# A change to a kernel

A Trainium2 kernel in raw Bass. Each change is traced through the code before it is run; then its result is given, and at the end why.

## The inputs

From the reference program:

~~~python
kernel_name = 'mk_flamingo_gated_d2_seqx_r4_308b7f'
~~~

The reference program's inputs, by name, type and shape:

~~~text
x: float32 [4, 512, 512]
ctx_1024: float32 [4, 512, 256]
fside_BxSx2_0: float32 [4, 512, 2]
g_xattn: float32 [2]
g_ffn: float32 [2]
L0_xattn_in_proj_w: float32 [512, 256]
L0_xattn_conv_w: float32 [512, 1, 4]
L0_xattn_conv_b: float32 [512]
L0_xattn_x_proj_w: float32 [48, 512]
L0_xattn_dt_proj_w: float32 [512, 16]
L0_xattn_dt_proj_b: float32 [512]
L0_xattn_A_log: float32 [512, 16]
L0_xattn_D: float32 [512]
L0_ffn_gate_w: float32 [512, 16]
L0_ffn_expert_bias: float32 [16]
L0_ffn_shared_gate_w: float32 [512, 256]
L0_ffn_shared_up_w: float32 [512, 256]
L0_ffn_shared_down_w: float32 [256, 512]
L0_ffn_experts_gate_up: float32 [16, 512, 512]
L0_ffn_experts_down: float32 [16, 256, 512]
L1_xattn_Wq: float32 [512, 512]
L1_xattn_Wkv: float32 [256, 1024]
L1_xattn_Wout: float32 [512, 512]
L1_xattn_bout: float32 [512]
L1_ffn_w1: float32 [2048, 512]
L1_ffn_w2: float32 [512, 2048]
~~~

## The kernel

This version passes the check below. Parts that the changes do not touch are left out, as marked.

~~~python
from contextlib import ExitStack
import numpy as np
import concourse.bass as bass
from concourse import mybir
F32 = mybir.dt.float32
BF16 = mybir.dt.bfloat16
I32 = mybir.dt.int32
U32 = mybir.dt.uint32
U8 = mybir.dt.uint8
ALU = mybir.AluOpType
ACT = mybir.ActivationFunctionType
AX = mybir.AxisListType
P = 128
B, L, D = 4, 512, 512
# ... lines 15 to 17 left out
TB = L // P
KD = D // P
KC = DC // P
E4 = D // P
NS = 16
R = 16
EPS = 1e-5
# ... lines 25 to 39 stand in the diff
        def sem(name):
            return ctx.enter_context(nc.semaphore("m_" + name))
        ctxT = sb("ctxT", [P, 2, KC, L])
        w_in = sb("w_in", [P, KC, D])
        w_xp = sb("w_xp", [P, E4, RX])
        w_dt = sb("w_dt", [R, D])
        conv_w = sb("conv_w", [P, E4, 4])
        conv_b = sb("conv_b", [P, E4])
        dt_b = sb("dt_b", [P, E4])
        negA = sb("negA", [P, G8 * PAIRS])
# ... lines 50 to 56 left out
        conv = sb("conv", [P, E4, L])
        u = sb("u", [P, E4, L])
        xdbl = sb("xdbl", [RX, L])
        ee = sb("ee", [P, 2, L])
# ... lines 61 to 67 stand in the diff
        dt2 = sb("dt2", [P, G8, L])
        C2 = sb("C2", [P, RC, L])
        dA = sb("dA", [P, RA, L])
        hs = sb("hs", [P, RH, 2, L])
        gate = sb("gate", [P, TB, L])
        ty = sb("ty", [P, E4, L])
        py = [ctx.enter_context(nc.psum_tensor(f"m_y{i}", [P, L], F32)) for i in range(E4)]
# ... lines 75 to 81 stand in the diff
        s_cst = sem("c_stored")
        s_d2 = [sem(f"dt_doubled{i}") for i in range(E4)]
        s_ln = sem("ln_steps")
        s_sd = sem("ln_std")
# ... lines 86 to 95 left out
        s_btc = sem("b_turned_copied")
        s_dtp = sem("dt_product")
        s_abs = sem("dt_abs")
        s_rel = sem("dt_relu")
        s_e = sem("exp_neg_abs")
        s_l = sem("ln1p")
        s_q = sem("series_steps")
        s_dt = sem("dt_ready")
        s_dtu = sem("dtu_ready")
# ... lines 105 to 110 stand in the diff
        s_hc = sem("output_terms")
        s_y = sem("summed")
        s_y0 = sem("sum_started")
        s_g = sem("gated")
        s_t = sem("y_turned")
        s_add = sem("added")
        block = ctx.enter_context(nc.Block())
        def where(J):
            return J // SLOTS, J % SLOTS // E4, J % E4
        def bank(p, et):
            return first[et] if p == 0 else pm
        @block.sync
        def _(sp):
            def load_ctx(p):
                if p >= 2:
# ... lines 126 to 140 stand in the diff
            def store_c(p):
                sp.wait_ge(s_xdc, p + 1)
                sp.dma_start(c_dram[p], xdbl[C0:C0 + NS, :]).then_inc(s_cst, 16)
                sp.wait_ge(s_cst, 16 * (p + 1))
            def load_c(N):
                p, q = N // PAIRS, N % PAIRS
                if N >= RC:
                    sp.wait_ge(s_hc, E4 * (N - RC + 1))
                for i in range(2):
                    sp.dma_start(C2[64 * i:64 * i + 64, N % RC],
                                 c_dram[p:p + 1, 2 * q + i, :].partition_broadcast(64)).then_inc(s_c[N % RC], 16)
            def double(p, et):
                sp.wait_ge(s_dt, E4 * p + et + 1)
                if p >= 1:
                    sp.wait_ge(s_dA, 2 * (SLOTS * p - E4 + et + 1))
# ... lines 156 to 160 left out
            for N in range(RC):
                load_c(N)
            for et in range(E4):
                double(0, et)
            for b in range(B):
                if b + 2 < B:
                    load_ctx(b + 2)
                for q in range(RC, PAIRS):
                    load_c(b * PAIRS + q)
                if b + 1 < B:
                    store_c(b + 1)
                    N = (b + 1) * PAIRS
                    load_c(N)
                    load_c(N + 1)
                    double(b + 1, 0)
                    double(b + 1, 1)
                    load_c(N + 2)
# ... lines 178 to 190 stand in the diff
                pool.tensor_tensor(hs[:, J % RH], hs[:, J % RH],
# ... lines 192 to 199 stand in the diff
                    act.wait_ge(s_dtu, E4 * p)
                    act.wait_ge(s_xd, p)
                for et in range(E4):
                    act.wait_ge(s_cv, 4 * (E4 * p + et + 1))
                    act.activation(u[:, et], conv[:, et], ACT.Silu, bias=conv_b[:, et:et + 1]).then_inc(s_u, 1)
            def gates(b):
# ... lines 206 to 209 left out
                for t in range(TB):
                    n = b * TB + t
                    act.activation(gate[:, t], x_sb[:, n], ACT.Silu, scale=rstd[:, n:n + 1],
                                   bias=nmr[:, n:n + 1]).then_inc(s_gate, 1)
            def copy_xdbl(p):
# ... lines 215 to 217 left out
                    act.wait_ge(s_dtp, E4 * p)
                    act.wait_ge(s_bt, p)
                act.activation(xdbl[:], (py[0] if p == 0 else pm)[0:RX, :], ACT.Copy).then_inc(s_xdc, 1)
# ... lines 221 to 227 stand in the diff
                m = E4 * p + et
# ... lines 229 to 234 stand in the diff
                z = bank(p, et)
# ... lines 236 to 248 stand in the diff
                p, n, tb = N // PAIRS, N % PAIRS * 2 + k // TB, k % TB
# ... lines 250 to 262 stand in the diff
                if q == 0:
                    act.wait_ge(s_d2[et], 64 * (b + 1))
                for h in range(2):
                    j, g = 2 * J + h, 2 * et + h
                    if j >= RA:
                        act.wait_ge(s_scan, j - RA + 1)
                    act.activation(dA[:, j % RA], dt2[:, g], ACT.Exp,
                                   scale=negA[:, g * PAIRS + q:g * PAIRS + q + 1]).then_inc(s_dA, 1)
            silu(0)
            act.preload_act_table_set("natural_log_exp_and_others")
            copy_xdbl(0)
            copy_b(0)
            for et in range(E4):
# ... lines 276 to 283 stand in the diff
            for J in range(LAST):
                b, s, N, et = J // SLOTS, J % SLOTS, J // E4, J % E4
                p = b + 1
# ... lines 287 to 293 stand in the diff
                if s == 5:
                    if p < B:
                        silu(p)
                    gates(b)
                    act.preload_act_table_set("natural_log_exp_and_others")
                if p < B:
                    if s == 8:
# ... lines 301 to 312 stand in the diff
                dve.tensor_scalar(diagD[:, et], ident[:], Dcol[:, et:et + 1], None, ALU.mult).then_inc(s_diag, 1)
            def convolve(p, et):
                m = E4 * p + et
                z = bank(p, et)
# ... lines 317 to 354 stand in the diff
                dve.wait_ge(s_dbu, j + 1)
                if J >= RH and h == 0:
                    dve.wait_ge(s_y, J - RH + 1)
                dve.tensor_tensor_scan(hs[:, J % RH, h], dA[:, j % RA], pd[j % RD][:], 0.0, ALU.mult, ALU.add)\
                    .then_inc(s_scan, 1)
            def gate_sum(b, et):
                dve.wait_ge(s_gate, TB * b + et + 1)
                dve.wait_ge(s_y, SLOTS * (b + 1) - E4 + et + 1)
# ... lines 363 to 365 left out
            def add(b, et):
                dve.wait_ge(s_t, E4 * b + et + 1)
                xv = x_sb[:, b * TB:(b + 1) * TB, et * P:(et + 1) * P]
                dve.scalar_tensor_tensor(xv, (first[et] if b == B - 1 else pm)[:].rearrange("p (t c) -> p t c", t=TB),
                                         tg[:, 0:1], xv, ALU.mult, ALU.add).then_inc(s_add, 1)
            def variances():
                dve.wait_ge(s_xld, 16)
                for t in range(NT):
                    dve.bn_stats(stats[:, t], x_sb[:, t]).then_inc(s_ln, 1)
# ... lines 375 to 378 left out
                dve.tensor_scalar(rstd[:], mv[:, :, 1], EPS, None, ALU.add).then_inc(s_ln, 1)
            def ln_columns():
                dve.wait_ge(s_sd, 1)
# ... lines 382 to 394 stand in the diff
                scan(J, 0)
                scan(J, 1)
                if b >= 1 and s < E4:
                    gate_sum(b - 1, s)
                if p < B and 1 <= s <= E4:
# ... lines 400 to 416 stand in the diff
                if p == 1 and et == 0:
                    pe.wait_ge(s_dttc, 1)
                if p >= 1 and et >= 1:
                    pe.wait_ge(s_cv, 4 * (E4 * p + et))
                if p >= 3 and et == 0:
                    pe.wait_ge(s_add, E4 * (p - 2))
                for k in range(KC):
                    last = pe.matmul(bank(p, et)[:], w_in[:, k, et * P:(et + 1) * P], ctxT[:, p % 2, k],
# ... lines 425 to 430 stand in the diff
                        pe.wait_ge(s_cv, 4 * E4 * (p + 1))
                    last = pe.matmul((py[0] if p == 0 else pm)[0:RX, :], w_xp[:, et], u[:, et], start=(et == 0),
                                     stop=(et == E4 - 1), skip_group_check=True)
# ... lines 434 to 439 stand in the diff
                                        xdbl[:, t * P:(t + 1) * P], ident[0:RX, 0:RX])
                last.then_inc(s_bt, 1)
            def dt_product(p, et):
                if p == 0:
                    pe.wait_ge(s_cv, 4 * (et + 1))
# ... lines 445 to 469 stand in the diff
                    last = pe.transpose(pd[j % RD][:, t * P:(t + 1) * P], dBuT[:, N % 2, t, g], ident[:])
                last.then_inc(s_dbu, 1)
            def sums(J):
                b, q, et = where(J)
# ... lines 474 to 478 left out
                pe.wait_ge(s_hc, J + 1)
                for h in range(2):
                    last = pe.matmul(py[et][64 * h:64 * h + 64, :], fold[:], hs[:, J % RH, h], start=False, stop=True,
                                     skip_group_check=True, tile_position=(0, 64 * h))
                last.then_inc(s_y, 1)
            def turn(b, et):
                pe.wait_ge(s_g, E4 * b + et + 1)
                if b < B - 1:
                    if et == 0 and b + 2 < B:
                        pe.wait_ge(s_dttc, E4 * (b + 3))
                    if et >= 1:
                        pe.wait_ge(s_add, E4 * b + et)
                z = first[et] if b == B - 1 else pm
                if b == B - 1 and et == 0:
                    pe.wait_ge(s_add, E4 * b)
                for t in range(TB):
                    last = pe.transpose(z[:, t * P:(t + 1) * P], ty[:, et, t * P:(t + 1) * P], ident[:])
                last.then_inc(s_t, 1)
# ... lines 497 to 500 left out
            for et in range(E4):
                dt_product(0, et)
            for et in range(E4):
                turn_dtu(0, et)
            pe.wait_ge(s_diag, E4)
            pe.wait_ge(s_dttc, E4)
            turn_inputs(0, 0)
            turn_inputs(0, 1)
            for J in range(LAST):
                b, s = J // SLOTS, J % SLOTS
                p = b + 1
                if J + 1 < LAST:
                    turn_inputs(J + 1, 0)
                if J >= 2:
                    sums(J - 2)
                if J + 1 < LAST:
                    turn_inputs(J + 1, 1)
                if p < B:
                    if s < E4:
                        project(p, s)
                    if s == 6:
                        project_u(p, (0, 1))
                    if s == 7:
# ... lines 524 to 535 stand in the diff
            for et in range(E4):
                turn(B - 1, et)
NE = 16
F = 256
KF = F // P
ST = 2 * NT + NE - 1
RING = 4
def moe(nc, x_sb, ident, tg, a, xg_dram, yg_dram, s_zero, v_dram):
    with ExitStack() as ctx:
        def sb(name, shape, dt=F32):
            return ctx.enter_context(nc.sbuf_tensor("e_" + name, shape, dt))
        def sem(name):
            return ctx.enter_context(nc.semaphore("e_" + name))
# ... lines 549 to 555 left out
        bias = sb("bias", [P, NE])
# ... lines 557 to 600 left out
        s_w = sem("weights_loaded")
# ... lines 602 to 632 left out
        block = ctx.enter_context(nc.Block())
        @block.sync
        def _(sp):
            sp.dma_start(w_gate[:], a["gate_w"].rearrange("(k p) e -> p k e", p=P)).then_inc(s_w, 16)
            sp.dma_start(bias[:], a["ex_bias"].partition_broadcast(P)).then_inc(s_w, 16)
            sp.dma_start(iota[:], a["iota"].partition_broadcast(P)).then_inc(s_w, 16)
# ... lines 639 to 647 left out
            def ready(r, turn):
                sp.wait_ge(s_wl[r], turn * 32)
# ... lines 650 to 673 left out
        def _(pool):
            pool.wait_ge(s_slot, 1)
            pool.wait_ge(s_zero, 32)
# ... lines 677 to 704 left out
        def _(act):
# ... lines 706 to 720 left out
            def tile(j, par, more=True):
                act.wait_ge(s_xt, NT + 1 + j)
                act.wait_ge(s_gu, NT + j - 1)
                act.activation(xgT[:, par], pxt[par][:], ACT.Copy).then_inc(s_xtc, 1)
# ... lines 725 to 744 left out
            for t in range(NT):
# ... lines 746 to 748 left out
                act.activation(va[:, t % 2, :, 0:HD], pxt[t % 2][:].rearrange("p k c -> p (k c)")
                               .rearrange("p (h d) -> p h d", h=NH), ACT.Copy).then_inc(s_vc, 1)
        @block.vector
        def _(dve):
            for t in range(NT):
                dve.bn_stats(stats[:, t], x_sb[:, t]).then_inc(s_ln, 1)
# ... lines 755 to 758 left out
            dve.tensor_scalar(rstd[:], mv[:, :, 1], EPS, None, ALU.add).then_inc(s_ln, 1)
# ... lines 760 to 804 left out
            dve.tensor_scalar(ends[:], cnt[:, 1], float(NT), None, ALU.add).then_inc(s_ej, 1)
# ... lines 806 to 861 left out
            for t in range(NT):
                dve.wait_ge(s_gat[t % 2], 32 * (t // 2 + 1))
                for k in range(2):
                    if k == 1:
                        dve.wait_ge(s_cmb, 2 * t + 1)
                    dve.scalar_tensor_tensor(x_sb[:, t], yk[:, t % 2, k], wk[:, k, t:t + 1], x_sb[:, t],
                                             ALU.mult, ALU.add).then_inc(s_cmb, 1)
# ... lines 869 to 875 left out
        def _(pe):
# ... lines 877 to 893 left out
            def turn(n, par):
                pe.wait_ge(s_hm, n + 1)
                if not (isinstance(n, int) and n < 2):
                    pe.wait_ge(s_htc, n)
                for k in range(KF):
                    last = pe.transpose(pht[:, 2 * par + k], hm[:, par, k * P:(k + 1) * P], ident[:])
                last.then_inc(s_ht, 1)
# ... lines 901 to 980 left out
def attention_inputs(nc, x_sb, ident, a, qk_dram):
    ITEMS = 2 * KD
    N = B * ITEMS
    with ExitStack() as ctx:
        def sb(name, shape, dt=F32):
            return ctx.enter_context(nc.sbuf_tensor("q_" + name, shape, dt))
        def sem(name):
            return ctx.enter_context(nc.semaphore("q_" + name))
# ... lines 989 to 1008 left out
        parts = sb("parts", [P, 4, 3, L], BF16)
# ... lines 1010 to 1013 left out
        s_w = sem("weights_loaded")
# ... lines 1015 to 1035 left out
        block = ctx.enter_context(nc.Block())
# ... lines 1037 to 1039 left out
        def _(sp):
            sp.dma_start(posT[:], a["posT"]).then_inc(s_w0, 16)
            sp.dma_start(freq[:], a["freq"]).then_inc(s_w0, 16)
            sp.dma_start(swap[:], a["swap"]).then_inc(s_w0, 16)
            sp.dma_start(sign[:], a["sign"]).then_inc(s_w0, 16)
            sp.dma_start(ctxT[:], a["ctxT"].rearrange("(k p) t -> p k t", p=P)).then_inc(s_w, 16)
            sp.dma_start(wk[:], a["wkv"][:, 0:D].rearrange("(k p) e -> p k e", p=P)).then_inc(s_w, 16)
            sp.dma_start(wq[:], a["wq"].rearrange("(k p) e -> p k e", p=P)).then_inc(s_w, 16)
            def store(i, m):
                n = i * ITEMS + m
                sp.wait_ge(s_p3, n + 1)
                dst = qk_dram[m % 2, :, bass.ds(i, 1), m // 2].rearrange("a o p t -> p (a o) t")
                sp.dma_start(dst, parts[:, m % 4]).then_inc(s_ps[m % 4], 16)
            with sp.Fori(0, B) as i:
                for m in range(ITEMS):
                    store(i, m)
            for r in range(4):
                sp.wait_ge(s_ps[r], 16 * N // 4)
# ... lines 1058 to 1072 left out
        def _(pool):
            def steps(i, m):
                if it := at(i, m, 2):
                    n, r = it[0] * ITEMS + it[1], it[1] % 4
                    pool.wait_ge(s_p1, n + 1)
                    if late(n, 4):
                        pool.wait_ge(s_p3, n - 3)
                    pool.tensor_tensor(r1[:, r], qr[:, r], parts[:, r, 0], ALU.subtract).then_inc(s_r1, 1)
                if it := at(i, m, 3):
                    n, r = it[0] * ITEMS + it[1], it[1] % 4
                    pool.wait_ge(s_p2, n + 1)
                    pool.tensor_tensor(parts[:, r, 2], r1[:, r], parts[:, r, 1], ALU.subtract).then_inc(s_p3, 1)
            run(pool, steps, 3)
        @block.scalar
        def _(act):
# ... lines 1088 to 1124 left out
        def _(dve):
# ... lines 1126 to 1173 left out
        def _(pe):
# ... lines 1175 to 1211 left out
def attention(nc, ident, identb, a, qk_dram, v_dram, m_dram, at_dram, wo, bo, w1, s_last):
    RG = 4
    with ExitStack() as ctx:
        def sb(name, shape, dt=F32):
            return ctx.enter_context(nc.sbuf_tensor("a_" + name, shape, dt))
        def sem(name):
            return ctx.enter_context(nc.semaphore("a_" + name))
# ... lines 1219 to 1249 left out
        s_e = sem("exps")
# ... lines 1251 to 1258 left out
        block = ctx.enter_context(nc.Block())
# ... lines 1260 to 1274 left out
        def _(sp):
# ... lines 1276 to 1312 left out
            sp.dma_start(bo[:], a["bo"].partition_broadcast(P)).then_inc(s_last, 16)
# ... lines 1314 to 1316 left out
        def _(pool):
            pool.memset(ks[KR:P, :, :, :], 1.0).then_inc(s_one, 1)
            pool.wait_ge(s_one, 3)
            pool.memset(ones[:], 1.0).then_inc(s_one, 1)
            pool.wait_ge(s_one, 4)
            def repeat(i, r):
                g = no(i, r)
                pool.wait_ge(s_r, g + 1)
                if after(i, r, 2):
                    pool.wait_ge(s_w, g - 1)
                pool.tensor_tensor(rw[:, r % 2], rd[:, r % 2].unsqueeze(3).broadcast_to([P, TB, G4, 32]),
                                   ones[:].rearrange("p (t h c) -> p t h c", t=TB, h=G4), ALU.mult).then_inc(s_rw, 1)
            def step(i, r):
                g, r2 = no(i, r), r % 2
                repeat(i, r)
                pool.wait_ge(s_a, g + 1)
                for j in range(G4):
                    dst = at_dram.rearrange("b (h d) t -> (b h) d t", d=HD)[bass.ds(g * G4 + j, 1)]
                    pool.dma_start(dst.rearrange("o d t -> (o d) t"), an[32 * j:32 * j + HD, r2])\
                        .then_inc(s_o[r2], 16)
            run(pool, step)
            for r2 in range(2):
                pool.wait_ge(s_o[r2], 64 * NG // 2)
        @block.scalar
        def _(act):
            def copy_max(i, r):
# ... lines 1343 to 1346 left out
                act.activation(mT[:, r % 2], pmt[0:3 * G4 * TB], ACT.Copy).then_inc(s_mc, 1)
            def exps(i, r, h):
                g = no(i, r)
                for kt in range(TB):
# ... lines 1351 to 1353 left out
                    act.activation(pr[:, r % 2, h, kt], pst[kt % 2][:], ACT.Exp).then_inc(s_e, 1)
            def copy_values(i, r):
# ... lines 1356 to 1360 left out
                act.activation(aT[:, r % 2], ppv[:], ACT.Copy).then_inc(s_pc, 1)
# ... lines 1362 to 1373 left out
        def _(dve):
# ... lines 1375 to 1427 left out
        def _(pe):
# ... lines 1429 to 1440 left out
            def turn(i, r):
                g = no(i, r)
                pe.wait_ge(s_n, g * 4 + 4)
                if after(i, r, 1):
                    pe.wait_ge(s_mc, g)
                if after(i, r, 4):
                    pe.wait_ge(s_a, g - 3)
                pe.transpose(pmt, m3[:, r % 2].rearrange("p a c -> p (a c)"), identb[:]).then_inc(s_mt, 1)
            def by_key(i, r, h, kt):
# ... lines 1450 to 1452 left out
                if h >= 1 or kt >= 2 or after(i, r, 1):
                    pe.wait_ge(s_e, g * 16 + (h * TB + kt - 1))
                pe.matmul(pst[kt % 2][:], ks[0:KM, ring, h, kt * P:(kt + 1) * P], qs[0:KM, ring, h],
                          start=True, stop=True).then_inc(s_t, 1)
            def values(i, r, kt):
                g, ring = no(i, r), r % RG
                if kt == 0:
                    pe.wait_ge(s_lv[ring], (i + r // RG) * 16 + 16)
                    pe.wait_ge(s_e, g * 16 + 16)
                    if after(i, r, 1):
                        pe.wait_ge(s_pc, g)
                for h in range(G4):
                    last = pe.matmul(ppv[32 * h:32 * h + VW], va[:, ring, kt, h * VW:(h + 1) * VW],
                                     pr[:, r % 2, h, kt], start=(kt == 0), stop=(kt == TB - 1),
                                     tile_position=(0, 32 * h))
                if kt == TB - 1:
                    last.then_inc(s_pv, 1)
# ... lines 1470 to 1515 left out
def attention_out_and_ffn(nc, x_sb, ident, identb, tg, a, wo, bo, w1, s_w, at_dram, out):
    with ExitStack() as ctx:
        def sb(name, shape, dt=F32):
            return ctx.enter_context(nc.sbuf_tensor("f_" + name, shape, dt))
        def sem(name):
            return ctx.enter_context(nc.semaphore("f_" + name))
# ... lines 1522 to 1560 left out
        s_q = sem("weight_rounding")
# ... lines 1562 to 1580 left out
        s_x = sem("x_ready")
# ... lines 1582 to 1584 left out
        block = ctx.enter_context(nc.Block())
# ... lines 1586 to 1598 left out
        def _(sp):
            for b in range(2):
                sp.dma_start(at[:, b], at_dram[b].rearrange("(k p) t -> p k t", p=P)).then_inc(s_at[b], 16)
            sp.dma_start(w2[:], a["w2T"].rearrange("(k p) e -> p k e", p=P)).then_inc(s_w2, 16)
            for b in range(2, B):
                sp.wait_ge(s_po, TB * (b - 1))
                sp.dma_start(at[:, b % 2], at_dram[b].rearrange("(k p) t -> p k t", p=P)).then_inc(s_at[b % 2], 16)
            with sp.Fori(0, NT) as t:
                sp.wait_ge(s_x, t + 1)
                sp.dma_start(out.rearrange("(t p) d -> t p d", p=P)[bass.ds(t, 1)].rearrange("o p d -> (o p) d"),
                             x_sb[:, bass.ds(t, 1), :].rearrange("p o d -> p (o d)")).then_inc(s_o, 16)
            sp.wait_ge(s_o, 16 * NT)
        @block.gpsimd
        def _(pool):
            pool.memset(ones[:], 1.0).then_inc(s_c, 1)
            pool.memset(magic[:, 0:1], MAGIC).then_inc(s_c, 1)
            pool.memset(magic[:, 1:2], -MAGIC).then_inc(s_c, 1)
            pool.wait_ge(s_k, 1)
            for t in range(NT):
                pool.tensor_tensor(x_sb[:, t], x_sb[:, t], bo[:], ALU.add).then_inc(s_xb, 1)
        @block.scalar
        def _(act):
# ... lines 1621 to 1628 left out
            for n, (w, wq) in enumerate(((w1, w1q), (w2, w2q))):
                act.activation(w[:], w[:], ACT.Identity, scale=rms[:, n:n + 1], bias=magic[:, 0:1]).then_inc(s_q, 1)
                act.wait_ge(s_q, 2 * n + 1)
                act.activation(wq[:], w[:], ACT.Sign, bias=magic[:, 1:2]).then_inc(s_q, 1)
# ... lines 1633 to 1636 left out
            def scale(b):
# ... lines 1638 to 1641 left out
            def copy_x(b):
                for t in range(b * TB, (b + 1) * TB):
                    act.wait_ge(s_xt, t + 1)
                    act.activation(xqT[:, :, t * P:(t + 1) * P],
                                   pht[:, KH // 2 * (t % 2):KH // 2 * (t % 2) + KD], ACT.Copy).then_inc(s_xtc, 1)
# ... lines 1647 to 1656 left out
            def step(i, r):
                t, v, u = i * 2 + r, i * 2 + (r - 1), i * 2 + (r - 2)
                if has(i, r, 2):
# ... lines 1660 to 1662 left out
                    act.activation(hqT[:, r], pht[:], ACT.Copy).then_inc(s_htc, 1)
# ... lines 1664 to 1667 left out
                if has(i, r, 0):
                    for c in range(2):
# ... lines 1670 to 1673 left out
                        act.activation(h[:, r, c * 2 * L:(c + 1) * 2 * L], pup[c][:].rearrange("p a l -> p (a l)"),
                                       ACT.Gelu, scale=c1r[:, r:r + 1]).then_inc(s_h, 1)
            run(act, step, 2)
        @block.vector
        def _(dve):
            dve.wait_ge(s_w, 48)
            dve.tensor_scalar(bo[:], bo[:], tg[:, 0:1], None, ALU.mult).then_inc(s_k, 1)
            dve.memset(am[:, NT:NT + 2], 1.0)
            def add(t):
                dve.wait_ge(s_po, t + 1)
                dve.wait_ge(s_xb, t + 1)
                dve.scalar_tensor_tensor(x_sb[:, t], pdn[t % 2][:], tg[:, 0:1], x_sb[:, t], ALU.mult, ALU.add)\
                    .then_inc(s_xa, 1)
            def weight_rms():
# ... lines 1688 to 1693 left out
                dve.tensor_scalar(back[:, 1:2], back[:, 1:2], tg[:, 1:2], None, ALU.mult).then_inc(s_k, 1)
            def variance(b):
                tiles = range(b * TB, (b + 1) * TB)
                dve.wait_ge(s_xa, (b + 1) * TB)
                for t in tiles:
                    dve.bn_stats(stats[:, t], x_sb[:, t]).then_inc(s_ln, 1)
# ... lines 1700 to 1704 left out
                dve.tensor_scalar(rstd[:, cols], mv[:, cols, 1], EPS, None, ALU.add).then_inc(s_ln, 1)
# ... lines 1706 to 1744 left out
            def step(i, r):
# ... lines 1746 to 1754 left out
                if has(i, r, 2):
                    dve.wait_ge(s_dn, u + 1)
                    xt = x_sb[:, bass.ds(u, 1), :].rearrange("p o d -> p (o d)")
                    dve.scalar_tensor_tensor(xt, pdn[r][:], c2[:, r], xt, ALU.mult, ALU.add).then_inc(s_x, 1)
                if has(i, r, 0):
# ... lines 1760 to 1772 left out
                    if has(i, r, 2):
                        dve.wait_ge(s_x, t - 1)
# ... lines 1775 to 1777 left out
        def _(pe):
# ... lines 1779 to 1793 left out
            for t in range(NT):
# ... lines 1795 to 1797 left out
                for k in range(KD):
                    last = pe.transpose(pht[:, KH // 2 * (t % 2) + k], xq[:, t, k * P:(k + 1) * P], identb[:])
                last.then_inc(s_xt, 1)
            pe.wait_ge(s_xtc, NT)
            def step(i, r):
                t, u = i * 2 + r, i * 2 + (r - 2)
                if has(i, r, 2):
# ... lines 1805 to 1807 left out
                    for k in range(KH):
                        last = pe.transpose(pht[:, k], hq[:, r, k * P:(k + 1) * P], identb[:])
# ... lines 1810 to 1820 left out
                if has(i, r, 2):
                    pe.wait_ge(s_htc, u + 1)
                    if has(i, r, 4):
                        pe.wait_ge(s_x, u - 1)
# ... lines 1825 to 1828 left out
def build(nc, a, out):
    def dram(name, shape, dt=F32):
        return nc.dram_tensor(name, shape, dt, kind="Internal").ap()
    c_dram = dram("c_dram", (B, NS, L))
    xg_dram = dram("xg_dram", (ST, P, D))
# ... lines 1834 to 1838 left out
    with ExitStack() as ctx:
        x_sb = ctx.enter_context(nc.sbuf_tensor("x_sb", [P, NT, D], F32))
        ident = ctx.enter_context(nc.sbuf_tensor("ident_sb", [P, P], F32))
# ... lines 1842 to 1864 stand in the diff
            @block.gpsimd
            def _(pool):
                pool.sem_clear(range(s_zero.num + 1, mark.num))
        attention_inputs(nc, x_sb, ident, a, qk_dram)
# ... lines 1869 to 1871 left out
        s_last = ctx.enter_context(nc.semaphore("last_weights_loaded"))
        attention(nc, ident, identb, a, qk_dram, v_dram, m_dram, at_dram, wo, bo, w1, s_last)
        attention_out_and_ffn(nc, x_sb, ident, identb, tg[:, 1:4:2], a, wo, bo, w1, s_last, at_dram, out)
def laid_out(z):
    def cols(v):
        return v.reshape(E4, P).T
    def spaced(v):
        w = np.zeros((D, 96), np.float32)
        w[:, 0:16], w[:, 32:48], w[:, 64:80] = v[:, 0:16], v[:, 16:32], v[:, 32:48]
        return w
    return {
# ... lines 1883 to 1885 left out
        "g_xattn": z["g_xattn"],
        "g_ffn": z["g_ffn"],
        "in_wT": z["L0_xattn_in_proj_w"].T,
        "conv_w": z["L0_xattn_conv_w"],
        "conv_b": cols(z["L0_xattn_conv_b"]),
        "xp_wT": spaced(z["L0_xattn_x_proj_w"].T),
        "dt_wT": z["L0_xattn_dt_proj_w"].T,
        "dt_b": cols(z["L0_xattn_dt_proj_b"]),
# ... lines 1894 to 1909 left out
def constants():
# ... lines 1911 to 1914 left out
    freq = np.zeros((2, P), np.float32)
# ... lines 1916 to 1942 left out
~~~

## The check

Each version is built for the chip and then run in the instruction-level simulator with its race detector on. The run must end, and the outputs must be finite and agree with the reference within bounds. A version can fail by a data race, a semaphore race, a deadlock, NaN or inf, wrong values, a read of memory that it has not written, or a refusal by the build. The simulator fills memory that was never written with NaN and refuses most reads of bytes that still belong to an earlier tile. The race detector takes semaphore waits and drains, with what follows from them, as order. Queue order serves between TensorE's matmuls and transposes, except in the row-tile case below; on another engine it does not order a compute instruction's write after an earlier compute instruction's read, whatever the distance. It also counts as data races, when nothing orders them, two engines on one PSUM bank and 32-partition quadrant, reads included; two matmuls from different row tiles of one tiling mode into one bank and quadrant; and two Pool instructions in which different Q7 cores both read or both write the same 16 partitions, the cores being counted from each operand's start partition. A wait on an engine's compute instruction covers its earlier compute instructions. Most reads of SBUF or PSUM bytes last written under another tensor's name are refused, padding included.

## Change 1, to the kernel above

~~~diff
--- before.py
+++ after.py
@@ -25,15 +25,19 @@
 LN_VAR = 2 * NT + 1
 LN_RSTD = 2 * NT + 2
 LN_READY = 2 * NT + 3
-def mamba(nc, x_sb, ident, tg, a, c_dram, xg_dram, zeros, s_zero):
+def mamba(nc, x_sb, ident, identb, tg, a, c_dram, xg_dram, zeros, s_zero):
     G8 = 2 * E4
     PAIRS = NS // 2
     SLOTS = PAIRS * E4
     LAST = B * SLOTS
     RH, RA, RC, RD = 3, 6, 4, 3
     R0, B0, C0, RX = 0, 32, 64, 96
-    ON_ACT = {0: (0, 1), 1: (2, 3), 2: (4, 5), 3: (6, 7)}
-    NA = sum(len(v) for v in ON_ACT.values())
+    ON_ACT = {0: (0, 1), 1: (2, 3), 2: (4, 5), 3: (6,)}
+    ON_POOL = {2: (7,)}
+    def by_act(N):
+        return 3 + 7 * N
+    def by_pool(N):
+        return 2 + N
     with ExitStack() as ctx:
         def sb(name, shape, dt=F32):
             return ctx.enter_context(nc.sbuf_tensor("m_" + name, shape, dt))
@@ -61,7 +65,6 @@
         ll = sb("ll", [P, 2, L])
         small = sb("small", [P, 2, L], U8)
         dt = sb("dt", [P, E4, L])
-        dtu = sb("dtu", [P, 2, L])
         dtuT = sb("dtuT", [P, 2, TB, D])
         BT = sb("BT", [P, 2, TB, NS])
         dBuT = sb("dBuT", [P, 2, TB, G8, P])
@@ -75,7 +78,10 @@
         pd = [ctx.enter_context(nc.psum_tensor(f"m_d{i}", [P, L], F32)) for i in range(RD)]
         pm = ctx.enter_context(nc.psum_tensor("m_misc", [P, L], F32))
         first = [pm] + pd
-        s_wld = sem("weights_loaded")
+        s_win = sem("w_in_loaded")
+        s_wld = sem("constants_loaded")
+        s_wa = sem("weights_loaded")
+        s_z0 = sem("zeros_ready")
         s_xld = sem("x_loaded")
         s_ctx = [sem(f"ctx_loaded{i}") for i in range(2)]
         s_c = [sem(f"c_loaded{i}") for i in range(RC)]
@@ -105,6 +111,8 @@
         s_dtt = sem("dtu_turned")
         s_dttc = sem("dtu_turned_copied")
         s_sa = sem("inputs_scaled_act")
+        s_sp = sem("inputs_scaled_pool")
+        s_sv = sem("inputs_scaled_dve")
         s_dA = sem("decay_ready")
         s_dbu = sem("input_ready")
         s_scan = sem("scanned")
@@ -126,15 +134,13 @@
                     sp.wait_ge(s_xin, E4 * (p - 1))
                 sp.dma_start(ctxT[:, p % 2], a["ctxT"][:, p * L:(p + 1) * L].rearrange("(k p) l -> p k l", p=P))\
                     .then_inc(s_ctx[p % 2], 16)
-            sp.dma_start(w_in[:], a["in_wT"].rearrange("(k p) e -> p k e", p=P)).then_inc(s_wld, 16)
+            sp.dma_start(w_in[:], a["in_wT"].rearrange("(k p) e -> p k e", p=P)).then_inc(s_win, 16)
             load_ctx(0)
-            sp.dma_start(conv_w[:], a["conv_w"].rearrange("(t p) o k -> p t (o k)", p=P)).then_inc(s_wld, 16)
-            sp.dma_start(conv_b[:], a["conv_b"]).then_inc(s_wld, 16)
-            sp.dma_start(w_xp[:], a["xp_wT"].rearrange("(k p) e -> p k e", p=P)).then_inc(s_wld, 16)
-            sp.dma_start(w_dt[:], a["dt_wT"]).then_inc(s_wld, 16)
-            sp.dma_start(dt_b[:], a["dt_b"]).then_inc(s_wld, 16)
+            sp.dma_start(ident[:], a["ident"]).then_inc(s_wld, 16)
             sp.dma_start(negA[:], a["A2"]).then_inc(s_wld, 16)
             sp.dma_start(Dcol[:], a["Dv"]).then_inc(s_wld, 16)
+            sp.dma_start(tg[:, 0:2], a["g_xattn"].partition_broadcast(P)).then_inc(s_wld, 16)
+            sp.dma_start(tg[:, 2:4], a["g_ffn"].partition_broadcast(P)).then_inc(s_wld, 16)
             sp.dma_start(fold[:], a["fold"]).then_inc(s_wld, 16)
             load_ctx(1)
             sp.dma_start(x_sb[:], a["x"].rearrange("(t p) d -> p t d", p=P)).then_inc(s_xld, 16)
@@ -178,13 +184,46 @@
                     double(b + 1, 2)
                     double(b + 1, 3)
                     load_c(N + 3)
+            sp.wait_ge(s_z0, 1)
             for c in range(2):
                 sp.dma_start(xg_dram.rearrange("j p d -> p j d")[:, :, c * D // 2:(c + 1) * D // 2],
                              zeros[:].unsqueeze(1).broadcast_to([P, ST, D // 2])).then_inc(s_zero, 16)
         @block.gpsimd
         def _(pool):
+            pool.memset(zeros[:], 0.0).then_inc(s_z0, 1)
+            def scale_input(N, k):
+                p, n, tb = N // PAIRS, N % PAIRS * 2 + k // TB, k % TB
+                pool.tensor_scalar(dBuT[:, N % 2, tb].rearrange("p g (i c) -> p g i c", i=2)[:, :, k // TB, :],
+                                   dtuT[:, p % 2, tb].rearrange("p (g c) -> p g c", g=G8),
+                                   BT[:, p % 2, tb, n:n + 1], None, ALU.mult).then_inc(s_sp, 1)
+            def scale_inputs(N, parts):
+                pool.wait_ge(s_dttc, E4 * (N // PAIRS + 1))
+                pool.wait_ge(s_btc, N // PAIRS + 1)
+                if N >= 2:
+                    pool.wait_ge(s_dbu, 2 * E4 * (N - 1))
+                for k in parts:
+                    scale_input(N, k)
+            def add_relu(p, et):
+                m = E4 * p + et
+                pool.wait_ge(s_q, 6 * m + 6)
+                pool.wait_ge(s_rel, m + 1)
+                pool.tensor_tensor(dt[:, et], dt[:, et], ll[:, et % 2], ALU.add).then_inc(s_dt, 1)
+            def times_u(p, et):
+                m = E4 * p + et
+                pool.wait_ge(s_dt, m + 1)
+                pool.tensor_tensor(conv[:, et], dt[:, et], u[:, et], ALU.mult).then_inc(s_dtu, 1)
+            for et in range(E4):
+                add_relu(0, et)
+                times_u(0, et)
+            scale_inputs(0, (6, 7))
             for J in range(LAST):
-                N, et = J // E4, J % E4
+                N, et, s, p = J // E4, J % E4, J % SLOTS, J // SLOTS + 1
+                if N + 1 < B * PAIRS and et in ON_POOL:
+                    scale_inputs(N + 1, ON_POOL[et])
+                if p < B and s in (14, 17, 20, 23):
+                    add_relu(p, (s - 14) // 3)
+                if p < B and s in (15, 18, 21, 24):
+                    times_u(p, (s - 15) // 3)
                 if et == 0:
                     pool.wait_ge(s_c[N % RC], 32 * (N // RC + 1))
                 pool.wait_ge(s_scan, 2 * J + 2)
@@ -192,8 +231,16 @@
                                    C2[:, N % RC].unsqueeze(1).broadcast_to([P, 2, L]), ALU.mult).then_inc(s_hc, 1)
         @block.scalar
         def _(act):
-            act.wait_ge(s_wld, 16 * 9)
+            act.dma_start(conv_w[:], a["conv_w"].rearrange("(t p) o k -> p t (o k)", p=P)).then_inc(s_wa, 16)
+            act.dma_start(conv_b[:], a["conv_b"]).then_inc(s_wa, 16)
+            act.dma_start(w_xp[:], a["xp_wT"].rearrange("(k p) e -> p k e", p=P)).then_inc(s_wa, 16)
+            act.dma_start(w_dt[:], a["dt_wT"]).then_inc(s_wa, 16)
+            act.dma_start(dt_b[:], a["dt_b"]).then_inc(s_wa, 16)
+            act.wait_ge(s_wld, 16 * 6)
+            act.activation(tg[:], tg[:], ACT.Tanh)
+            act.activation(identb[:], ident[:], ACT.Copy)
             act.activation(negA[:], negA[:], ACT.Exp).then_inc(s_negA0, 1)
+            act.wait_ge(s_wa, 16 * 5)
             def silu(p):
                 if p >= 1:
                     act.wait_ge(s_y0, E4 * p)
@@ -221,7 +268,8 @@
             def copy_b(p):
                 act.wait_ge(s_bt, p + 1)
                 if p >= 2:
-                    act.wait_ge(s_sa, NA * PAIRS * (p - 1))
+                    act.wait_ge(s_sp, by_pool(PAIRS * (p - 1) - 1))
+                    act.wait_ge(s_sa, by_act(PAIRS * (p - 1) - 1))
                 src = (py[1] if p == 0 else pm)[:, 0:TB * RX].rearrange("p (t e) -> p t e", t=TB)
                 act.activation(BT[:, p % 2], src[:, :, B0:B0 + NS], ACT.Copy).then_inc(s_btc, 1)
             def logs(p, et):
@@ -229,6 +277,7 @@
                 act.wait_ge(s_dtp, m + 1)
                 if m >= 2:
                     act.wait_ge(s_dt, m - 1)
+                    act.wait_ge(s_e, m - 1)
                 if p >= 1:
                     act.wait_ge(s_d2[et], 64 * p)
                     act.wait_ge(s_dtu, m - E4 + 1)
@@ -236,13 +285,15 @@
                 act.activation(ee[:, et % 2], z[:], ACT.Abs, bias=dt_b[:, et:et + 1]).then_inc(s_abs, 1)
                 act.activation(dt[:, et], z[:], ACT.Relu, bias=dt_b[:, et:et + 1]).then_inc(s_rel, 1)
                 act.wait_ge(s_abs, m + 1)
-                act.activation(ee[:, et % 2], ee[:, et % 2], ACT.Exp, scale=-1.0).then_inc(s_e, 1)
+                act.wait_ge(s_rel, m + 1)
+                act.activation(z[:], ee[:, et % 2], ACT.Exp, scale=-1.0).then_inc(s_e, 1)
                 act.wait_ge(s_e, m + 1)
-                act.activation(ll[:, et % 2], ee[:, et % 2], ACT.Ln, bias=1.0).then_inc(s_l, 1)
+                act.activation(ll[:, et % 2], z[:], ACT.Ln, bias=1.0).then_inc(s_l, 1)
             def copy_dtu(p, et):
                 act.wait_ge(s_dtt, E4 * p + et + 1)
                 if p >= 2 and et == 0:
-                    act.wait_ge(s_sa, NA * PAIRS * (p - 1))
+                    act.wait_ge(s_sp, by_pool(PAIRS * (p - 1) - 1))
+                    act.wait_ge(s_sa, by_act(PAIRS * (p - 1) - 1))
                 act.activation(dtuT[:, p % 2, :, et * P:(et + 1) * P],
                                bank(p, et)[:].rearrange("p (t c) -> p t c", t=TB), ACT.Copy).then_inc(s_dttc, 1)
             def scale_input(N, k):
@@ -250,13 +301,13 @@
                 act.activation(dBuT[:, N % 2, tb].rearrange("p g (i c) -> p g i c", i=2)[:, :, k // TB, :],
                                dtuT[:, p % 2, tb].rearrange("p (g c) -> p g c", g=G8),
                                ACT.Copy, scale=BT[:, p % 2, tb, n:n + 1]).then_inc(s_sa, 1)
-            def scale_inputs(N, et):
-                for k in ON_ACT.get(et, ()):
-                    if k == 0:
-                        act.wait_ge(s_dttc, E4 * (N // PAIRS + 1))
-                        act.wait_ge(s_btc, N // PAIRS + 1)
-                        if N >= 2:
-                            act.wait_ge(s_dbu, 2 * E4 * (N - 1))
+            def scale_inputs(N, parts):
+                if 0 in parts:
+                    act.wait_ge(s_dttc, E4 * (N // PAIRS + 1))
+                    act.wait_ge(s_btc, N // PAIRS + 1)
+                    if N >= 2:
+                        act.wait_ge(s_dbu, 2 * E4 * (N - 1))
+                for k in parts:
                     scale_input(N, k)
             def decays(J):
                 b, q, et = where(J)
@@ -276,8 +327,7 @@
                 logs(0, et)
             for et in range(E4):
                 copy_dtu(0, et)
-            for et in range(E4):
-                scale_inputs(0, et)
+            scale_inputs(0, (0, 1, 2))
             act.wait_ge(s_negA, 1)
             decays(0)
             decays(1)
@@ -287,7 +337,7 @@
                 if J + 2 < LAST:
                     decays(J + 2)
                 if N + 1 < B * PAIRS:
-                    scale_inputs(N + 1, et)
+                    scale_inputs(N + 1, ON_ACT[et])
                 if s == 4 and b == 0:
                     act.wait_ge(s_ln, LN_VAR)
                     act.activation(rstd[:], rstd[:], ACT.Sqrt).then_inc(s_sd, 1)
@@ -301,12 +351,13 @@
                         copy_xdbl(p)
                     if s == 10:
                         copy_b(p)
-                    if 12 <= s < 16:
-                        logs(p, s - 12)
-                    if s in (16, 18, 20, 22):
-                        copy_dtu(p, (s - 16) // 2)
+                    if s in (11, 14, 17, 20):
+                        logs(p, (s - 11) // 3)
+                    if 23 <= s < 27:
+                        copy_dtu(p, s - 23)
         @block.vector
         def _(dve):
+            dve.wait_ge(s_wld, 16 * 6)
             dve.wait_ge(s_negA0, 1)
             dve.tensor_scalar(negA[:], negA[:], -1.0, None, ALU.mult).then_inc(s_negA, 1)
             for et in range(E4):
@@ -317,38 +368,33 @@
                 dve.wait_ge(s_xin, m + 1)
                 if p >= 1:
                     dve.wait_ge(s_u, E4 * p)
-                    dve.wait_ge(s_q, 6 * E4 * p)
+                    dve.wait_ge(s_dtt, m - E4 + 1)
                 dve.tensor_scalar(conv[:, et], z[:], conv_w[:, et, 3:4], None, ALU.mult).then_inc(s_cv, 1)
                 for k in range(1, 4):
                     dve.wait_ge(s_cv, 4 * m + k)
                     dve.scalar_tensor_tensor(conv[:, et, k:L], z[:, 0:L - k], conv_w[:, et, 3 - k:4 - k],
                                              conv[:, et, k:L], ALU.mult, ALU.add).then_inc(s_cv, 1)
             def series_first(p, et):
-                m, r = E4 * p + et, et % 2
-                q = conv[:, et]
-                dve.wait_ge(s_e, m + 1)
+                m, q, e = E4 * p + et, conv[:, et], bank(p, et)
+                dve.wait_ge(s_l, m + 1)
                 dve.wait_ge(s_u, E4 * (p + 1))
-                dve.tensor_scalar(q, ee[:, r], -0.25, None, ALU.mult).then_inc(s_q, 1)
-                dve.tensor_scalar(small[:, r], ee[:, r], 1.0 / 32, None, ALU.is_lt).then_inc(s_q, 1)
+                dve.tensor_scalar(q, e[:], -0.25, None, ALU.mult).then_inc(s_q, 1)
+                dve.tensor_scalar(small[:, et % 2], e[:], 1.0 / 32, None, ALU.is_lt).then_inc(s_q, 1)
                 dve.wait_ge(s_q, 6 * m + 1)
-                dve.scalar_tensor_tensor(q, q, 1.0 / 3, ee[:, r], ALU.add, ALU.mult).then_inc(s_q, 1)
+                dve.scalar_tensor_tensor(q, q, 1.0 / 3, e[:], ALU.add, ALU.mult).then_inc(s_q, 1)
+            def series_last(p, et):
+                m, q, e = E4 * p + et, conv[:, et], bank(p, et)
                 dve.wait_ge(s_q, 6 * m + 3)
-                dve.scalar_tensor_tensor(q, q, -0.5, ee[:, r], ALU.add, ALU.mult).then_inc(s_q, 1)
-            def series_last(p, et):
-                m, r = E4 * p + et, et % 2
-                q = conv[:, et]
+                dve.scalar_tensor_tensor(q, q, -0.5, e[:], ALU.add, ALU.mult).then_inc(s_q, 1)
                 dve.wait_ge(s_q, 6 * m + 4)
-                dve.scalar_tensor_tensor(q, q, 1.0, ee[:, r], ALU.add, ALU.mult).then_inc(s_q, 1)
+                dve.scalar_tensor_tensor(e[:], q, 1.0, e[:], ALU.add, ALU.mult).then_inc(s_q, 1)
                 dve.wait_ge(s_q, 6 * m + 5)
-                dve.wait_ge(s_l, m + 1)
-                dve.copy_predicated(ll[:, r], small[:, r], q).then_inc(s_q, 1)
-                dve.wait_ge(s_q, 6 * m + 6)
-                dve.wait_ge(s_rel, m + 1)
-                dve.tensor_tensor(dt[:, et], dt[:, et], ll[:, r], ALU.add).then_inc(s_dt, 1)
-                dve.wait_ge(s_dt, m + 1)
-                if m >= 2:
-                    dve.wait_ge(s_dtt, m - 1)
-                dve.tensor_tensor(dtu[:, r], dt[:, et], u[:, et], ALU.mult).then_inc(s_dtu, 1)
+                dve.copy_predicated(ll[:, et % 2], small[:, et % 2], e[:]).then_inc(s_q, 1)
+            def scale_input(N, k):
+                p, n, tb = N // PAIRS, N % PAIRS * 2 + k // TB, k % TB
+                dve.tensor_scalar(dBuT[:, N % 2, tb].rearrange("p g (i c) -> p g i c", i=2)[:, :, k // TB, :],
+                                  dtuT[:, p % 2, tb].rearrange("p (g c) -> p g c", g=G8),
+                                  BT[:, p % 2, tb, n:n + 1], None, ALU.mult).then_inc(s_sv, 1)
             def scan(J, h):
                 j = 2 * J + h
                 dve.wait_ge(s_dA, j + 1)
@@ -382,13 +428,17 @@
                 dve.reciprocal(rstd[:], rstd[:]).then_inc(s_ln, 1)
                 dve.wait_ge(s_ln, LN_RSTD)
                 dve.scalar_tensor_tensor(nmr[:], mv[:, :, 0], -1.0, rstd[:], ALU.mult, ALU.mult).then_inc(s_ln, 1)
-            dve.wait_ge(s_wld, 16 * 9)
+            dve.wait_ge(s_wa, 16 * 5)
             for et in range(E4):
                 convolve(0, et)
             variances()
             for et in range(E4):
                 series_first(0, et)
                 series_last(0, et)
+            dve.wait_ge(s_dttc, E4)
+            dve.wait_ge(s_btc, 1)
+            for k in (3, 4, 5):
+                scale_input(0, k)
             for J in range(LAST):
                 b, s = J // SLOTS, J % SLOTS
                 p = b + 1
@@ -400,17 +450,19 @@
                     convolve(p, s - 1)
                 if b == 0 and s == 4:
                     ln_columns()
-                if p < B and 13 <= s <= 20:
-                    (series_last if s % 2 == 0 else series_first)(p, (s - 13) // 2)
-                if b >= 1 and 24 <= s < 28:
-                    add(b - 1, s - 24)
+                if p < B and s in (12, 15, 18, 21):
+                    series_first(p, (s - 12) // 3)
+                if p < B and s in (13, 16, 19, 22):
+                    series_last(p, (s - 13) // 3)
+                if b >= 1 and 27 <= s < 31:
+                    add(b - 1, s - 27)
             for et in range(E4):
                 gate_sum(B - 1, et)
             for et in range(E4):
                 add(B - 1, et)
         @block.tensor
         def _(pe):
-            pe.wait_ge(s_wld, 16 * 9)
+            pe.wait_ge(s_win, 16)
             def project(p, et):
                 if et == 0:
                     pe.wait_ge(s_ctx[p % 2], 16 * (p // 2 + 1))
@@ -425,6 +477,8 @@
                                      start=(k == 0), stop=(k == KC - 1))
                 last.then_inc(s_xin, 1)
             def project_u(p, parts):
+                if p == 0:
+                    pe.wait_ge(s_wa, 16 * 5)
                 for et in parts:
                     pe.wait_ge(s_u, E4 * p + et + 1)
                     if et == 0 and p >= 1:
@@ -434,6 +488,8 @@
                 if et == E4 - 1:
                     last.then_inc(s_xd, 1)
             def turn_b(p):
+                if p == 0:
+                    pe.wait_ge(s_wld, 16 * 6)
                 pe.wait_ge(s_xdc, p + 1)
                 for t in range(TB):
                     last = pe.transpose((py[1] if p == 0 else pm)[:, t * RX:(t + 1) * RX],
@@ -445,25 +501,28 @@
                 elif et == 0:
                     pe.wait_ge(s_btc, p + 1)
                 else:
-                    pe.wait_ge(s_rel, E4 * p + et)
+                    pe.wait_ge(s_q, 6 * (E4 * p + et))
                 pe.matmul(bank(p, et)[:], w_dt[:, et * P:(et + 1) * P], xdbl[R0:R0 + R, :], start=True,
                           stop=True).then_inc(s_dtp, 1)
             def turn_dtu(p, et):
                 pe.wait_ge(s_dtu, E4 * p + et + 1)
                 if p == 0:
-                    pe.wait_ge(s_rel, et + 1)
+                    pe.wait_ge(s_q, 6 * (et + 1))
                 elif et == 0:
-                    pe.wait_ge(s_rel, E4 * (p + 1))
+                    pe.wait_ge(s_q, 6 * E4 * (p + 1))
                 else:
                     pe.wait_ge(s_dttc, E4 * p + et)
                 for t in range(TB):
-                    last = pe.transpose(bank(p, et)[:, t * P:(t + 1) * P], dtu[:, et % 2, t * P:(t + 1) * P], ident[:])
+                    last = pe.transpose(bank(p, et)[:, t * P:(t + 1) * P], conv[:, et, t * P:(t + 1) * P], ident[:])
                 last.then_inc(s_dtt, 1)
             def turn_inputs(J, h):
                 N, et = J // E4, J % E4
                 j, g = 2 * J + h, 2 * et + h
                 if et == 0 and h == 0:
-                    pe.wait_ge(s_sa, NA * (N + 1))
+                    pe.wait_ge(s_sa, by_act(N))
+                    pe.wait_ge(s_sp, by_pool(N))
+                    if N == 0:
+                        pe.wait_ge(s_sv, 3)
                 if j >= RD:
                     pe.wait_ge(s_scan, j - RD + 1)
                 for t in range(TB):
@@ -524,12 +583,12 @@
                         project_u(p, (2, 3))
                     if s == 9:
                         turn_b(p)
-                    if 11 <= s < 15:
-                        dt_product(p, s - 11)
-                    if s in (15, 17, 19, 21):
-                        turn_dtu(p, (s - 15) // 2)
-                if b >= 1 and 23 <= s < 27:
-                    turn(b - 1, s - 23)
+                    if s in (10, 13, 16, 19):
+                        dt_product(p, (s - 10) // 3)
+                    if 22 <= s < 26:
+                        turn_dtu(p, s - 22)
+                if b >= 1 and 26 <= s < 30:
+                    turn(b - 1, s - 26)
             sums(LAST - 2)
             sums(LAST - 1)
             pe.wait_ge(s_scan, 2 * LAST)
@@ -1842,23 +1901,8 @@
         identb = ctx.enter_context(nc.sbuf_tensor("identb_sb", [P, P], BF16))
         tg = ctx.enter_context(nc.sbuf_tensor("tg_sb", [P, 4], F32))
         zeros = ctx.enter_context(nc.sbuf_tensor("zeros_sb", [P, D // 2], F32))
-        s_x = ctx.enter_context(nc.semaphore("gates_loaded"))
         s_zero = ctx.enter_context(nc.semaphore("slots_zeroed"))
-        with nc.Block() as block:
-            @block.gpsimd
-            def _(pool):
-                pool.memset(zeros[:], 0.0)
-            @block.sync
-            def _(sp):
-                sp.dma_start(tg[:, 0:2], a["g_xattn"].partition_broadcast(P)).then_inc(s_x, 16)
-                sp.dma_start(tg[:, 2:4], a["g_ffn"].partition_broadcast(P)).then_inc(s_x, 16)
-                sp.dma_start(ident[:], a["ident"]).then_inc(s_x, 16)
-            @block.scalar
-            def _(act):
-                act.wait_ge(s_x, 48)
-                act.activation(tg[:], tg[:], ACT.Tanh)
-                act.activation(identb[:], ident[:], ACT.Copy)
-        mamba(nc, x_sb, ident, tg[:, 0:1], a, c_dram, xg_dram, zeros, s_zero)
+        mamba(nc, x_sb, ident, identb, tg, a, c_dram, xg_dram, zeros, s_zero)
         moe(nc, x_sb, ident, tg[:, 2:3], a, xg_dram, yg_dram, s_zero, v_dram)
         mark = ctx.enter_context(nc.semaphore("first_after_moe"))
         with nc.Block() as block:
~~~

### Trace

1. Hunks in order.
- `mamba` takes `identb` and all of `tg`; scaling parts split: ACT 7 per N, Pool part 7; `by_act`, `by_pool`.
- `dtu` dropped; semaphores `s_win`, `s_wa`, `s_z0`, `s_sp`, `s_sv` added.
- SP: `w_in` on `s_win`; six loads on `s_wld`; zero store waits `s_z0`.
- Pool: `zeros` memset, `scale_input`, `add_relu`, `times_u` (into `conv`).
- ACT: five loads on `s_wa`, Tanh, `identb` copy; `logs` writes Exp into bank `z`; slots moved.
- DVE: series runs on the PSUM bank `e`; parts 3 to 5 of N=0; slots moved.
- PE: waits changed, `turn_dtu` reads `conv`; slots moved.
- `build`: opening block removed.

2. Load counts. `s_wld`: ident, negA, Dcol, tg twice, fold = 6, so 96; `s_wa`: 5 loads, 80; both waited at full count. PE waits `s_wa` before `w_xp` in `project_u(0)` and `s_wld` in `turn_b(0)` before reading `ident`; `w_dt` and `fold` are read later on the same queue. Tanh on `tg` has no increment, but DVE waits `s_negA0`, raised by the later Exp, which covers it before `add` reads `tg[:, 0:1]`, the same column as before. `zeros` is ordered by `s_z0`. Closed.

3. Scaling counts. E4=4, PAIRS=8, SLOTS=32, TB=4. N=0: ACT 3, DVE 3, Pool 2, all eight k. Later N: ACT 2+2+2+1=7, Pool 1. After N, `s_sa`=3+7N and `s_sp`=2+N, matching the helpers. `turn_inputs(J,0)` at et 0 waits both, plus `s_sv>=3` for N=0. `copy_b(2)` waits `by_pool(7)`=9 and `by_act(7)`=52, the last readers of `BT[:,0]`. DVE's reads of `BT[:,0]` and `dtuT[:,0]` precede its scans, which ACT's `decays` waits on through `s_scan`. ACT's write of `dBuT[:,0]` for N=2 waits `s_dbu>=8`, after PE read N=0. Counts agree.

4. Bank `z` in `logs`. Exp overwrites `z` after `s_abs` and `s_rel` reach m+1; Ln waits `s_e`. Is `ee[:, et%2]` rewritten too early? `s_e>=m-1` covers Exp m-2. Ln's write of `ll[:, et%2]` follows `s_dt>=m-1`, Pool's read for m-2. DVE touches the bank only after `s_l>=m+1`, so ACT and DVE never share it. For p>=1 and et>=1 the next `dt_product` into `pm` waits `s_q>=6m`, the previous `copy_predicated`. For p=0 each et has its own bank, and `turn_dtu` waits `6*(et+1)`. Each DVE instruction has one PSUM tensor input; all PSUM writes are fp32; Pool operands are all SBUF.

5. Same-engine hazards in the series, m=0: `s_q` 1 writes q, 2 writes `small`, 3 waits 1, 4 waits 3, 5 waits 4 and writes `e` (reads 1 to 4 covered), 6 waits 5. Six increments per m. `small[:, r]` rewritten at m after the read at m-2: DVE waits `s_l>=m+1`, ACT waited `s_dt>=m-1`, Pool waited `s_q>=6(m-2)+6`. The chain holds.

6. `conv` as `dtu`. `times_u` writes `conv[:, et]` after `s_dt>=m+1`, whose `add_relu` waited `s_q>=6m+6`, covering DVE's reads of q. PE reads after `s_dtu>=m+1`. `convolve(p,et)` waits `s_dtt>=m-3`, the transpose of (p-1,et). `series_first` waits `s_u>=4(p+1)`, Silu's reads. `add_relu` writing `dt[:, et]` follows ACT's wait on `s_d2`, and Relu follows `s_dtu>=m-3`. `silu` waits `s_dtu>=E4*p` for `u`. Nothing open.

7. `pm` sequence in batch b, p=b+1: `turn_b` s9, `copy_b` s10, `dt_product` 10/13/16/19, `turn_dtu` 22 to 25, `turn` 26 to 29. `turn_dtu(p,0)` waits `s_q>=24(p+1)`; `turn(b-1,0)` at b=1 waits `s_dttc>=12`, `copy_dtu(2,3)`; at b=3 no p work exists. `project(3,0)` waits `s_add>=4`, the adds of b=1. `project(2,0)` shows no printed wait of its own for `copy_dtu(1,3)` (`s_dttc>=8`). A chain covers it: ACT `scale_inputs(8)` waits `s_dttc>=8` at J=28, and PE waits `by_act(8)` at J=31, before J=32.

8. Deadlock, prologue. ACT `logs(0,2)` needs `s_dt>=1`: Pool `add_relu(0,0)` needs `s_q>=6`, DVE needs `s_l>=1` and `s_u>=4`, available. PE issues four `dt_product`, then `turn_dtu(0,et)` needing Pool `times_u`; `copy_dtu` follows all logs. No cycle; the old two-slot `dtu` wait is gone.

9. Deadlock, steady state (slot s of the batch).
- PE at s issues `turn_inputs(s+1)`, needing scan j-2 (scan(s-1,1), scan(s,0)), and `sums(s-2)`, needing Pool hc(s-2). DVE scan(s) needs PE slot s-1, `sums(s-3)` and `decays(s)` from ACT slot s-2. ACT `decays(J+2)` needs scans of J-1.
- PE10 `dt_product(0)` waits `copy_b` at ACT10, which needs PE9. ACT11 `logs(0)`, DVE12, DVE13: scan(12) and scan(13) need PE11, PE12.
- PE13 `dt_product(1)` waits DVE13; scan(13,1) needs `turn_inputs(13,1)` from PE12. Free.
- Pool14 `add_relu(0)` needs DVE13. ACT17 `logs(2)` needs it; ACT20 `logs(3)` needs Pool17, which needs DVE16.
- PE22 needs DVE22 `series_last(3)` and Pool15. PE23 needs Pool18 and ACT23 `copy_dtu(0)`, which needs PE22; ACT23's `decays(25)` needs scans of 22. PE24 needs Pool21. PE25 needs Pool24, after hc(23) and Pool23 `add_relu(3)`.
- PE26 needs ACT26; PE27 needs DVE27 `add(0)`, scan(27) from PE26. DVE30 `add(3)` needs PE29.
- Pool `scale_inputs(N+1)` at J=4N+2 needs `s_dbu>=8N`, issued by PE J=4N-2, and PE needs it at J=4N+3. For N+1=8, J=30, it needs `s_dttc>=8` from ACT26. Last: N+1=31 at J=122, total 33=`by_pool(31)`.
- SP `double(p,et)` waits `s_dt` from Pool14, 17, 20 or 23 (et 0 to 3); loads up to `load_c(N+1)` precede it, and Pool up to s31 needs only q<=7. `load_c(N+2)` waits hc(27). ACT needs `s_d2[0]` at s30 and `s_d2[2]` at the next s0; both depend only on earlier slots. No cycle.

10. Pool partition rule. Every new Pool operand starts at partition 0 over 128 partitions, so each core keeps its own 16. Pool's `hs` write is unchanged and waits `s_scan`. `dBuT` part 7 is disjoint from ACT's parts, and the Pool rewrite waits `s_dbu`.

11. Semaphores. ACT waiting on `s_sa` against its own increments and waits on compute counters see one incrementing engine each. `s_q` comes from DVE only, `s_dt` and `s_dtu` from Pool only. Net four more semaphores; `s_zero` is still allocated before `mamba`, so the clear range covers them. SBUF shrinks by 4 KiB.

12. Values. dt=relu+log1p as before; the series result lands in `e` and is copied where `small` is set; dtu=dt*u. Matmuls into reused banks use `start=True`; whether transposes over engine-written data overwrite depends on builder flags not printed, and the banks held matmul data before too.

13. No fault is established. The riskiest new access is DVE reading and writing `pm` between ACT's Ln and PE's next product, closed by `dve.wait_ge(s_l, m + 1)` and `pe.wait_ge(s_q, 6 * (E4 * p + et))`. Residual risk lies in left-out waits and in builder acceptance of Pool's strided `tensor_scalar`. The version should pass.

Verdict before the run: it passes the check (chance of passing: 77 in 100).

### Result

The version passed the check. It also gave the right result on a Trainium2 chip.

## Why change 1 passed

A near version failed with a data race:

~~~text
PsumBankConflict: PSUM bank conflict (core 0): DVE READ(m_misc) and the earlier Activation READ(m_misc) both use PSUM bank 7, partitions 0-31, and nothing orders them: the earlier instruction is Activation instruction #18 and engine DVE is only synchronized with Activation instructions through #17.
Prior Instruction I-795 : ACT Activation wait:S[m_exp_neg_abs]>=1 out=[dt.float32@m_ll_set:[[1024, 128], [1, 512]]] in=[dt.float32@m_misc_set:[[512, 128], [1, 512]], 1, 1, 0] func=ActivationFunctionType.Ln  update:S[m_ln1p]++1
[cut]
~~~

From that version to this one:

~~~diff
--- before.py
+++ after.py
@@ -377,5 +377,5 @@
             def series_first(p, et):
                 m, q, e = E4 * p + et, conv[:, et], bank(p, et)
-                dve.wait_ge(s_e, m + 1)
+                dve.wait_ge(s_l, m + 1)
                 dve.wait_ge(s_u, E4 * (p + 1))
                 dve.tensor_scalar(q, e[:], -0.25, None, ALU.mult).then_inc(s_q, 1)
@@ -388,5 +388,4 @@
                 dve.scalar_tensor_tensor(q, q, -0.5, e[:], ALU.add, ALU.mult).then_inc(s_q, 1)
                 dve.wait_ge(s_q, 6 * m + 4)
-                dve.wait_ge(s_l, m + 1)
                 dve.scalar_tensor_tensor(e[:], q, 1.0, e[:], ALU.add, ALU.mult).then_inc(s_q, 1)
                 dve.wait_ge(s_q, 6 * m + 5)
~~~

The change makes the PSUM bank `z` hold the Exp result, so two engines now read it. ACT reads it in `act.activation(ll[:, et % 2], z[:], ACT.Ln, bias=1.0).then_inc(s_l, 1)`, and DVE reads it as `e[:]` in the series. The rule comes from the check and from the Trainium skill, "PSUM — Partial Sum Buffer": two engines on one bank and 32-partition quadrant collide, even when both only read.

The line that keeps it right is `dve.wait_ge(s_l, m + 1)` at the head of `series_first`. Ln is ACT's last access to `z` in `logs`, so all six DVE instructions that touch `e` come after it.

The near version had `dve.wait_ge(s_e, m + 1)` there, which covers only the Exp, and it waited on `s_l` only in `series_last`, before DVE's write of `e[:]`. The message matches: the prior instruction is the Ln reading `m_misc`, Activation #18, with DVE synchronized only through #17, likely the Exp just before it. For p=0 and et=0, `bank` gives `first[0]`, which is `pm`. The DVE read is likely the `-0.25` scaling, its first read of `e[:]`.

The original kernel also waited on `s_e`, safely, because both engines read `ee` in SBUF. For p>=1 and et>=1, the reuse of `pm` by `dt_product` is held by `pe.wait_ge(s_q, 6 * (E4 * p + et))`.

The trace in hindsight. Step 4 decided it: DVE reaches the bank only after `s_l>=m+1`; step 13 named that wait. Step 9 is false in "`turn_inputs(s+1)`, needing scan j-2 (scan(s-1,1), scan(s,0))" only as to the index: `s_scan >= j - RD + 1` is a count of j-2, which covers scan j-3; the two scans named are right. Step 2 rested on left-out lines for `project_u(0)` and `turn_b(0)` preceding `dt_product(0, et)`; step 11's clear range is printed, but that it covers the new semaphores rests on how semaphores are numbered, which nothing printed states. The result settles the doubts of steps 12 and 13: the build accepted Pool's strided `tensor_scalar`, and values agreed in the simulator and on the chip.

To carry over. When a change moves an intermediate from SBUF into a PSUM bank that two engines use, check that the second engine's first access waits for the first engine's last access to that bank, reads included, and not merely for the write that produced the data.
